# A change to a kernel

A Trainium2 kernel in Tile for eight cores. Each change is traced through the code before it is run; then its result is given, and at the end why.

## The inputs

From the reference program:

~~~python
kernel_name = 'mk_flamingo_gated_d1_seqx_r4_30e847'
~~~

The reference program's inputs, by name, type and shape, before any split over the cores:

~~~text
x: bfloat16 [4, 1024, 256]
ctx_1024: bfloat16 [4, 154, 256]
g_xattn: bfloat16 [1]
g_ffn: bfloat16 [1]
L0_xattn_w_q: bfloat16 [256, 256]
L0_xattn_w_k: bfloat16 [256, 256]
L0_xattn_w_v: bfloat16 [256, 256]
L0_xattn_w_o: bfloat16 [256, 256]
L0_ffn_router_w: bfloat16 [8, 256]
L0_ffn_router_b: bfloat16 [8]
L0_ffn_expert_w: bfloat16 [8, 256, 256]
L0_ffn_expert_b: bfloat16 [8, 256]
~~~

## The kernel

This version passes the check below.

~~~python
import numpy as np
from concourse import mybir, replica_groups as rg
from concourse.libnrt import PhysicalAddress
from concourse.masks import make_identity
import concourse.bass as bass
ET = mybir.EngineType
A = mybir.AluOpType
AF = mybir.ActivationFunctionType
AX = mybir.AxisListType
GROUP = [list(range(8))]
BF = mybir.dt.bfloat16
F32 = mybir.dt.float32
NT = 4
KV = 154
NR = KV - 128
EPS = 1e-5
STAG = 3.0
W = 0.1
def input_shard_spec():
    ab = ("core_a", "core_b")
    return {
        "x": (ab, "hbm", None),
        "ctx_1024": (ab, None, None),
        "L0_ffn_expert_w": (("core_a", "core_b", "hbm"), None, None),
        "L0_ffn_expert_b": (("core_a", "core_b", "hbm"), None),
    }
def _consts():
    p = np.arange(128)
    c = np.zeros((128, 40), np.float32)
    c[:, 0] = (p % 32 == 16) | (p % 32 == 17)
    c[:, 1] = -0.5
    c[:, 2] = EPS
    for j in range(4):
        c[:, 4 + j] = (p // 32 == j)
        c[:, 8 + j] = (p // NR == j)
    for e in range(8):
        c[:, 12 + e] = 2.0 ** (7 - e)
        c[:, 28 + e] = (-1.0) ** (e + 1)
    c[:, 20:24] = EPS
    c[:, 24:28] = -0.5
    return c
class Sched:
    def __init__(self, free, slots):
        self.ops, self.free, self.slots = {}, dict(free), dict(slots)
    def op(self, name, engs, deps=(), takes=None, holds=(), at=0.0, lat=None):
        self.ops[name] = dict(name=name, engs=engs, deps=[d for d in deps if d], takes=takes, holds=list(holds), at=at,
                              idx=len(self.ops), extra=lat or 0.0)
    @staticmethod
    def hop(a, b):
        if a == b:
            return {"PE": 0.0, "DVE": 0.06, "ACT": 0.04, "Pool": 0.1}.get(a, 0.0)
        return 0.2
    def plan(self, w=0.1, win=0.02):
        ops = self.ops
        users = {n: [] for n in ops}
        for o in ops.values():
            for d in o["deps"]:
                users[d].append(o["name"])
        tail = {}
        def path(n):
            if n not in tail:
                o = ops[n]
                dur = min(v[0] for v in o["engs"].values()) + o["extra"]
                tail[n] = dur + max([path(u) + 0.15 for u in users[n]], default=0.0)
            return tail[n]
        for n in ops:
            path(n)
        left = {n: sum(1 for u in ops.values() if n in u["holds"]) for n in ops}
        done, busy, order = {}, dict(self.free), []
        slots = {k: [(0.0, i) for i in range(v)] for k, v in self.slots.items()}
        self.slot = {}
        todo = list(ops)
        while todo:
            best = None
            for n in todo:
                o = ops[n]
                if any(d not in done for d in o["deps"]):
                    continue
                if o["takes"] and not slots[o["takes"]]:
                    continue
                ready = o["at"]
                if o["takes"]:
                    ready = max(ready, min(slots[o["takes"]])[0])
                for e, (dur, _) in o["engs"].items():
                    t = max(busy[e], ready)
                    for d in o["deps"]:
                        t = max(t, done[d][1] + self.hop(done[d][0], e) + ops[d]["extra"])
                    key = (t + (dur if len(o["engs"]) > 1 else min(v[0] for v in o["engs"].values())) * 0.5 - w * tail[n], o["idx"])
                    if best is None or key < best[0]:
                        best = (key, n, e, t, dur)
            assert best, sorted(todo)
            _, n, e, t, dur = best
            o = ops[n]
            todo.remove(n)
            busy[e] = t + dur
            done[n] = (e, t + dur)
            if o["takes"]:
                sl = min(slots[o["takes"]])
                self.slot[n] = sl[1]
                slots[o["takes"]].remove(sl)
            for h in o["holds"]:
                left[h] -= 1
                if left[h] == 0:
                    end = max(done[u][1] for u in ops if u in done and h in ops[u]["holds"]) + 0.2
                    slots[ops[h]["takes"]].append((end, self.slot[h]))
            order.append((t, len(order), n, e))
        self.trace = sorted(order)
        self.end = {n: done[n][1] for n in ops}
        return max(done[n][1] + ops[n]["extra"] for n in ops)
    def run(self):
        for t, _, n, e in self.trace:
            self.ops[n]["engs"][e][1]()
def kernel(tc, ins, outs):
    nc = tc.nc
    out = outs[0]
    x_d, ctx_d = ins["x"], ins["ctx_1024"]
    outv = out.rearrange("b s d -> (b s) d").rearrange("(r p t) d -> t p r d", r=8, p=128)
    V, S, G, T = nc.vector, nc.scalar, nc.gpsimd, nc.tensor
    with (
        tc.sbuf_pool(name="w", bufs=1) as wp,
        tc.psum_pool(name="psc", bufs=1) as psc,
        tc.psum_pool(name="pm", bufs=4) as pmp,
        tc.manual_schedule(engines={ET.PE, ET.Activation, ET.DVE, ET.SP, ET.Pool}),
    ):
        def mm(o, l, r, start=True, stop=True, **k):
            return T.matmul(o, l, r, start=start, stop=stop, **k)
        def sb(nm, shape, dt=BF):
            return wp.tile(shape, dt, name=nm)
        SC = psc.tile([128, 4, 512], F32, name="sc")
        def half(q, n):
            h = 256 * q.slot[n]
            return SC[:, :, h:h + 256]
        def misc(shape, dt=F32):
            return pmp.tile(shape, dt, name="ms")
        ident = sb("ident", [128, 128])
        make_identity(nc, ident[:])
        epsc = sb("epsc", [128, 2], F32)
        mhalf = sb("mhalf", [128, 2], F32)
        G.memset(epsc[:], EPS)
        G.memset(mhalf[:], -0.5)
        x_sb = sb("x_sb", [128, NT, 256])
        xv = x_d[0].rearrange("(p t) d -> p t d", p=128)
        ctx_sb = sb("ctx_sb", [77, 2, 256])
        wraw = {nm: sb(f"w{nm}_raw", [128, 2, 256]) for nm in "kqvo"}
        we_raw = sb("we_raw", [128, 2, 256])
        cst = sb("cst", [128, 40], F32)
        gg = sb("gg", [128, 2])
        rw_sb = sb("rw_sb", [8, 256])
        rb_b = sb("rb_b", [128, 8])
        eb_sb = sb("eb_sb", [128, 2])
        def wsrc(nm):
            return ins[f"L0_xattn_w_{nm}"].rearrange("(c p) d -> p c d", p=128)
        nc.sync.dma_start(out=x_sb[:, 0:2], in_=xv[:, 0:2])
        nc.sync.dma_start(out=ctx_sb[:], in_=ctx_d[0].rearrange("(p j) d -> p j d", j=2))
        nc.sync.dma_start(out=wraw["k"][:], in_=wsrc("k"))
        nc.sync.dma_start(out=wraw["q"][:], in_=wsrc("q"))
        nc.sync.dma_start(out=x_sb[:, 2:4], in_=xv[:, 2:4])
        nc.sync.dma_start(out=wraw["v"][:], in_=wsrc("v"))
        nc.sync.dma_start(out=wraw["o"][:], in_=wsrc("o"))
        nc.sync.dma_start(out=we_raw[:], in_=ins["L0_ffn_expert_w"][0].rearrange("(c p) d -> p c d", p=128))
        nc.sync.dma_start(out=rw_sb[:], in_=ins["L0_ffn_router_w"][:, :])
        nc.sync.dma_start(out=eb_sb[:], in_=ins["L0_ffn_expert_b"][0].rearrange("(c p) -> p c", p=128))
        cst_d = nc.inline_tensor(_consts(), name="cst_masks")
        G.dma_start(out=cst[:], in_=cst_d[:, :])
        G.dma_start(out=gg[:, 0:1], in_=ins["g_xattn"][:].unsqueeze(0).to_broadcast([128, 1]))
        G.dma_start(out=gg[:, 1:2], in_=ins["g_ffn"][:].unsqueeze(0).to_broadcast([128, 1]))
        G.dma_start(out=rb_b[:], in_=ins["L0_ffn_router_b"][:].unsqueeze(0).to_broadcast([128, 8]))
        wT = {nm: sb(f"w{nm}T", [128, 2, 512]) for nm in "qk"}
        wT["v"] = sb("wvT", [128, 2, 256])
        wT["o"] = sb("woT", [128, 2, 256])
        dum = sb("dum", [128, 512])
        V.memset(dum[:], 0.0)
        warm = sb("warm", [128, 1], F32)
        S.activation(warm[:], dum[:, 0:1], AF.Exp)
        V.memset(wT["k"][:], 0.0)
        V.memset(wT["q"][:], 0.0)
        ctxT = sb("ctxT", [128, 2, 128 + 4 * NR])
        vaug = sb("vaug", [128, 16, 17])
        vrem = sb("vrem", [4 * NR, 4, 4, 17])
        V.memset(vaug[:], 1.0)
        kp = sb("kp", [128, 4, KV])
        krem = sb("krem", [128, 4, 4, NR])
        qT = sb("qT", [128, NT, 4, 128])
        tg = sb("tg", [128, 2], F32)
        G_ = [sb(f"G{t}", [128, 20]) for t in range(NT)]
        for t in range(NT):
            V.memset(G_[t][:, 0:1], 0.0)
        rmR = cst[:, 4:8].unsqueeze(1).unsqueeze(3)
        rmB = cst[0:4 * NR, 8:12]
        def transposes(raw, o=None):
            pt = misc([128, 2, 256], BF)
            for dc in range(2):
                for oc in range(2):
                    T.transpose(pt[:, dc, 128 * oc:128 * oc + 128], raw[:, oc, 128 * dc:128 * dc + 128], ident[:])
            return pt
        def hpad(nm):
            return wT[nm][:].rearrange("p c (g w) -> p (c g) w", w=32)[:, :, 0:16]
        wz = misc([128, 512])
        for _ in range(5):
            mm(wz[:], dum[:, 0:128], dum[:])
        P = [sb(f"P{t}", [128, 20, 128]) for t in range(NT)]
        On = [sb(f"On{t}", [128, 16, 16]) for t in range(NT)]
        OT = [sb(f"OT{t}", [128, 2, 128]) for t in range(NT)]
        x1b = [sb(f"x1b{t}", [128, 256]) for t in range(NT)]
        x1T = [sb(f"x1T{t}", [128, 2, 128]) for t in range(NT)]
        xm = [sb(f"xm{t}", [128, 4, 2, 128]) for t in range(NT)]
        mB = [sb(f"mB{t}", [128, 5, 128]) for t in range(NT)]
        yy = [sb(f"y{t}", [128, 256], F32) for t in range(NT)]
        sm = [sb(f"sm{t}", [128, 96], F32) for t in range(NT)]
        land = [sb(f"land{t}", [128, 8, 256]) for t in range(NT)]
        weT = sb("weT_all", [128, 8, 512])
        weT_own = sb("weT_own", [128, 2, 256])
        rwT = sb("rwT", [128, 2, 8])
        mv = sb("mv1", [128, NT, 2], F32)
        rstd1 = sb("rstd1", [128, NT], F32)
        ve1 = sb("ve1", [128, NT], F32)
        st1 = sb("st1", [128, NT, 6], F32)
        xn = [sb(f"xn{t}", [128, 256]) for t in range(NT)]
        xnT = [sb(f"xnT{t}", [128, 2, 128]) for t in range(NT)]
        wsum = sb("wsum", [128, 4], F32)
        V.memset(wsum[:], 0.0)
        wec = sb("wec", [128, 2, 256])
        rwc = sb("rwc", [8, 256])
        with tc.collective(replica_groups=GROUP, shared_outs=[weT[:]] + [l[:] for l in land], sems=1 + NT) as cc:
            q = Sched({"PE": 2.4, "ACT": 1.5, "DVE": 2.1, "Pool": 3.0}, {"ms": 4, "sc": 2})
            H = {}
            def copy(dst, src, n, f32, scale=None):
                def act():
                    if scale is None:
                        S.copy(dst(), src())
                    else:
                        S.activation(dst(), src(), AF.Copy, scale=scale)
                def dve():
                    if scale is None:
                        V.tensor_copy(dst(), src())
                    else:
                        V.tensor_scalar(out=dst(), in0=src(), scalar1=scale, scalar2=None, op0=A.mult)
                return {"ACT": (0.05 + n / 1200, act), "DVE": (0.065 + n / (960 if f32 or scale is not None else 1920), dve)}
            def evac(name, src, dst, view, n, f32, deps=(), only=None, scale=None):
                e = copy(dst, view, n, f32, scale)
                if only:
                    e = {only: e[only]}
                q.op(name, e, [src, *deps], holds=[src])
            def p_ctr():
                H["ctr"] = pt = misc([128, 2, 2, 80], BF)
                for j in range(2):
                    for c in range(2):
                        T.transpose(pt[:, c, j, 0:77], ctx_sb[:, j, 128 * c:128 * c + 128], ident[:77, :77])
            q.op("ctr", {"PE": (0.35, p_ctr)}, takes="ms", at=2.7)
            evac("ctxT", "ctr", lambda: ctxT[:, :, 0:KV].rearrange("p c (j s) -> p c j s", j=2),
                 lambda: H["ctr"][:, :, :, 0:77], 308, False)
            def wtr(nm, raw, at, deps=()):
                def f():
                    H[nm + "tr"] = transposes(raw)
                q.op(nm + "tr", {"PE": (0.4, f)}, deps, takes="ms", at=at)
            wtr("k", wraw["k"], 3.1)
            wtr("q", wraw["q"], 3.5)
            wtr("v", wraw["v"], 4.4)
            wtr("o", wraw["o"], 4.8)
            for nm in "kq":
                evac(f"w{nm}T", nm + "tr", lambda nm=nm: hpad(nm),
                     lambda nm=nm: H[nm + "tr"][:].rearrange("p c (g w) -> p (c g) w", w=16), 512, False)
            evac("wvT", "vtr", lambda: wT["v"][:], lambda: H["vtr"][:], 512, False)
            q.op("tg", {"ACT": (0.1, lambda: S.activation(tg[:], gg[:], AF.Tanh))}, at=5.2)
            evac("woT", "otr", lambda: wT["o"][:], lambda: H["otr"][:], 512, False, deps=["tg"], scale=tg[:, 0:1])
            def p_kmm():
                kps = half(q, "kmm")
                for c in range(4):
                    for dc in range(2):
                        mm(kps[:, c, 0:KV], wT["k"][:, dc, 128 * c:128 * c + 128],
                           ctxT[:, dc, 0:KV], start=dc == 0, stop=dc == 1)
            q.op("kmm", {"PE": (0.7, p_kmm)}, ["wkT", "ctxT"], takes="sc")
            q.op("kp", {"ACT": (0.66, lambda: S.activation(
                kp[:], half(q, "kmm")[:, :, 0:KV], AF.Identity, bias=cst[:, 0:1]))},
                ["kmm"], holds=["kmm"])
            def p_crep():
                for j in range(1, 4):
                    G.tensor_copy(ctxT[:, :, 128 + NR * j:128 + NR * j + NR], ctxT[:, :, 128:KV])
            q.op("crep", {"Pool": (0.5, p_crep)}, ["ctxT"])
            q.op("krem", {"Pool": (0.84, lambda: G.tensor_tensor(
                out=krem[:], in0=kp[:, :, 128:KV].unsqueeze(2).to_broadcast([128, 4, 4, NR]),
                in1=rmR.to_broadcast([128, 4, 4, NR]), op=A.mult))}, ["kp"])
            q.op("vrem1", {"Pool": (0.14, lambda: G.tensor_copy(
                vrem[:, :, :, 16], rmB.unsqueeze(1).to_broadcast([4 * NR, 4, 4])))}, at=4.0)
            def p_vmm():
                H["vmm"] = vps = misc([128, 256])
                for dc in range(2):
                    mm(vps[:], ctxT[:, dc, 0:128], wT["v"][:, dc, :], start=dc == 0, stop=dc == 1)
            def p_rmm():
                H["rmm"] = vrp = misc([4 * NR, 256])
                for dc in range(2):
                    mm(vrp[:], ctxT[:, dc, 128:128 + 4 * NR], wT["v"][:, dc, :], start=dc == 0, stop=dc == 1)
            q.op("vmm", {"PE": (0.3, p_vmm)}, ["wvT", "ctxT"], takes="ms")
            evac("vaug", "vmm", lambda: vaug[:, :, 0:16], lambda: H["vmm"][:].rearrange("p (h d) -> p h d", h=16), 256, True)
            q.op("rmm", {"PE": (0.3, p_rmm)}, ["wvT", "crep"], takes="ms")
            q.op("vrem", {"DVE": (0.335, lambda: V.tensor_tensor(
                out=vrem[:, :, :, 0:16], in0=H["rmm"][:].rearrange("p (u j d) -> p u j d", u=4, j=4),
                in1=rmB.unsqueeze(1).unsqueeze(3).to_broadcast([4 * NR, 4, 4, 16]), op=A.mult))}, ["rmm"], holds=["rmm"])
            def p_wsum():
                V.reduce_sum(out=wsum[:, 0:2], in_=we_raw[:], axis=AX.X)
            q.op("wsum", {"DVE": (0.6, p_wsum)}, at=5.3)
            q.op("wsum2", {"DVE": (0.33, lambda: V.reduce_sum(out=wsum[0:8, 2:3], in_=rw_sb[:], axis=AX.X))}, at=5.4)
            q.op("wsum3", {"DVE": (0.07, lambda: V.tensor_scalar(
                out=wsum[:, 0:3], in0=wsum[:, 0:3], scalar1=1.0 / 256, scalar2=None, op0=A.mult))}, ["wsum", "wsum2"])
            q.op("wsum4", {"DVE": (0.07, lambda: V.scalar_tensor_tensor(
                out=wsum[:, 0:2], in0=eb_sb[:], scalar=-1.0 / 256, in1=wsum[:, 0:2], op0=A.mult, op1=A.add))}, ["wsum3"])
            q.op("wec", {"Pool": (1.0, lambda: G.tensor_tensor(
                out=wec[:], in0=we_raw[:], in1=wsum[:, 0:2].unsqueeze(2).to_broadcast([128, 2, 256]), op=A.subtract))}, ["wsum4"])
            q.op("rwc", {"Pool": (0.57, lambda: G.tensor_tensor(
                out=rwc[:], in0=rw_sb[:], in1=wsum[0:8, 2:3].to_broadcast([8, 256]), op=A.subtract))}, ["wsum3"])
            wtr("e", wec, 0.0, ["wec"])
            evac("weT", "etr", lambda: weT_own[:], lambda: H["etr"][:], 512, False)
            inc = []
            def p_bc():
                inc.append(cc.remote_dma_broadcast_einops(weT[:], weT_own[:].rearrange("p c o -> p (c o)"),
                                                          remote_sem=cc.sems[0], repeat="R p f -> S p R f"))
            q.op("bc", {"Pool": (0.1, p_bc)}, ["weT"], lat=3.5)
            q.op("bcw", {"Pool": (0.05, lambda: cc.wait_inc(cc.sems[0], inc[0], acquire=[weT[:]]))}, ["bc"])
            def p_rtr():
                H["rtr"] = pt = misc([128, 2, 8], BF)
                for dc in range(2):
                    T.transpose(pt[:, dc, :], rwc[:, 128 * dc:128 * dc + 128], ident[:8, :8])
            q.op("rtr", {"PE": (0.1, p_rtr)}, ["rwc"], takes="ms")
            evac("rwT", "rtr", lambda: rwT[:], lambda: H["rtr"][:], 16, False)
            for t in range(NT):
                q.op(f"st{t}", {"DVE": (0.335, lambda t=t: V.bn_stats(st1[:, t], x_sb[:, t, :]))}, at=2.4 if t < 2 else 4.0)
                q.op(f"ag{t}", {"DVE": (0.08, lambda t=t: V.bn_aggr(mv[:, t, :], st1[:, t]))}, [f"st{t}"])
            def p_rs(a, n):
                s_ = slice(a, a + n)
                G.tensor_tensor(out=ve1[:, s_], in0=mv[:, s_, 1], in1=epsc[:, 0:n], op=A.add)
                G.tensor_tensor(out=rstd1[:, s_], in0=ve1[:, s_], in1=mhalf[:, 0:n], op=A.pow)
            q.op("rs0", {"Pool": (0.75, lambda: p_rs(0, 1))}, ["ag0"])
            q.op("rs1", {"Pool": (0.75, lambda: p_rs(1, 1))}, ["ag1"])
            q.op("rs2", {"Pool": (0.9, lambda: p_rs(2, 2))}, ["ag2", "ag3"])
            for t in range(NT):
                q.op(f"xn{t}", {"DVE": (0.256, lambda t=t: V.tensor_scalar(
                    out=xn[t][:], in0=x_sb[:, t, :], scalar1=mv[:, t, 0:1], scalar2=rstd1[:, t:t + 1],
                    op0=A.subtract, op1=A.mult))}, [f"rs{min(t, 2)}"])
                def p_xtr(t=t):
                    H[f"xtr{t}"] = pt = misc([128, 2, 128], BF)
                    for dc in range(2):
                        T.transpose(pt[:, dc, :], xn[t][:, 128 * dc:128 * dc + 128], ident[:])
                q.op(f"xtr{t}", {"PE": (0.2, p_xtr)}, [f"xn{t}"], takes="ms")
                evac(f"xnT{t}", f"xtr{t}", lambda t=t: xnT[t][:], lambda t=t: H[f"xtr{t}"][:], 256, False)
                def p_q(t=t):
                    H[f"q{t}"] = qp = misc([128, 4, 128])
                    for c in range(4):
                        for dc in range(2):
                            mm(qp[:, c, :], wT["q"][:, dc, 128 * c:128 * c + 128], xnT[t][:, dc, :], start=dc == 0, stop=dc == 1)
                q.op(f"q{t}", {"PE": (0.6, p_q)}, [f"xnT{t}", "wqT"], takes="ms")
                evac(f"qT{t}", f"q{t}", lambda t=t: qT[:, t], lambda t=t: H[f"q{t}"][:], 512, True)
            def p_s(t, i):
                scv = half(q, f"s{t}{i}").rearrange("p b (u n) -> p b u n", u=2)
                if i < 2:
                    for j in range(2):
                        for r in range(4):
                            c = 2 * i + j
                            mm(scv[:, r, j, :], kp[32 * r:32 * r + 32, c, 0:128], qT[32 * r:32 * r + 32, t, c, :])
                else:
                    for c in range(4):
                        mm(scv[0:4 * NR, c // 2, c % 2, :], krem[:, c], qT[:, t, c, :])
            def p_e(t, i):
                sc = half(q, f"s{t}{i}")
                if i < 2:
                    S.activation(P[t][:, 8 * i:8 * i + 8, :].rearrange("p (b u) n -> p b (u n)", u=2), sc, AF.Exp, scale=0.25)
                else:
                    S.activation(P[t][0:4 * NR, 16:20, :].rearrange("p (b u) n -> p b (u n)", u=2), sc[0:4 * NR, 0:2], AF.Exp,
                                 scale=0.25)
            def p_pv(t):
                H[f"pv{t}"] = O = misc([128, 16, 17])
                k = 0
                for r in range(4):
                    for c in range(4):
                        mm(O[:, 4 * c + r, :], P[t][:, 8 * (c // 2) + 2 * r + c % 2, :], vaug[:, 4 * c + r, :], start=k == 0, stop=False,
                           skip_group_check=True)
                        k += 1
                for c in range(4):
                    mm(O[:, 4 * c:4 * c + 4, :], P[t][0:4 * NR, 16 + c, :], vrem[:, c], start=False, stop=c == 3,
                       skip_group_check=True)
            def p_otr(t):
                H[f"ot{t}"] = pt = misc([128, 2, 128], BF)
                Onf = On[t][:].rearrange("p h d -> p (h d)")
                for dc in range(2):
                    T.transpose(pt[:, dc, :], Onf[:, 128 * dc:128 * dc + 128], ident[:])
            def p_wo(t):
                H[f"x1{t}"] = xp = misc([128, 256])
                mm(xp[:], ident[:], x_sb[:, t, :], start=True, stop=False)
                for dc in range(2):
                    mm(xp[:], OT[t][:, dc, :], wT["o"][:, dc, :], start=False, stop=dc == 1)
            def p_tx(t):
                H[f"tx{t}"] = pt = misc([128, 2, 128], BF)
                for dc in range(2):
                    T.transpose(pt[:, dc, :], x1b[t][:, 128 * dc:128 * dc + 128], ident[:])
            def p_lr(t):
                H[f"lr{t}"] = lp = misc([128, 8])
                for dc in range(2):
                    mm(lp[:], x1T[t][:, dc, :], rwT[:, dc, :], start=dc == 0, stop=dc == 1)
            def p_mask(t):
                H[f"mp{t}"] = mp = misc([128, 5, 128], BF)
                for j in range(5):
                    T.transpose(mp[:, j, :], G_[t][:, 12 + j:13 + j].to_broadcast([128, 128]), ident[:])
            def p_z(t, j):
                if j == 0:
                    H[f"z{t}"] = misc([128, 2, 256])
                Z = H[f"z{t}"]
                for dc in range(2):
                    mm(Z[:], xm[t][:, j, dc, :], weT[:, 2 * j:2 * j + 2, 256 * dc:256 * dc + 256],
                       start=(j == 0 and dc == 0), stop=(j == 3 and dc == 1))
            for t in range(NT):
                m = sm[t]
                D = cst[:, 12:20]
                def p_rstd(m=m):
                    G.tensor_tensor(out=m[:, 24:25], in0=m[:, 23:24], in1=epsc[:, 0:1], op=A.add)
                    G.tensor_tensor(out=m[:, 25:26], in0=m[:, 24:25], in1=mhalf[:, 0:1], op=A.pow)
                def p_std(t=t, m=m):
                    G.tensor_tensor(out=m[:, 26:27], in0=m[:, 24:25], in1=m[:, 25:26], op=A.mult)
                    G.tensor_tensor(out=G_[t][:, 16:17], in0=m[:, 26:27], in1=m[:, 22:23], op=A.subtract)
                    G.tensor_tensor(out=m[:, 27:28], in0=m[:, 25:26], in1=tg[:, 1:2], op=A.mult)
                def p_sel(m=m):
                    G.tensor_tensor(out=m[:, 32:33], in0=m[:, 27:28], in1=m[:, 36:37], op=A.mult)
                    G.tensor_tensor(out=m[:, 34:35], in0=m[:, 32:33], in1=m[:, 33:34], op=A.mult)
                    G.tensor_tensor(out=m[:, 35:36], in0=m[:, 32:33], in1=m[:, 34:35], op=A.subtract)
                for i in range(3):
                    q.op(f"s{t}{i}", {"PE": (0.22 if i < 2 else 0.3, lambda t=t, i=i: p_s(t, i))}, [f"qT{t}", "kp" if i < 2 else "krem"], takes="sc")
                    q.op(f"e{t}{i}", {"ACT": ((0.904, 0.904, 0.478)[i], lambda t=t, i=i: p_e(t, i))}, [f"s{t}{i}"], holds=[f"s{t}{i}"])
                q.op(f"pv{t}", {"PE": (0.7, lambda t=t: p_pv(t))}, [f"e{t}{i}" for i in range(3)] + ["vaug", "vrem", "vrem1"], takes="ms")
                q.op(f"rc{t}", {"DVE": (0.165, lambda t=t, m=m: V.reciprocal(m[:, 0:16], H[f"pv{t}"][:, :, 16]))}, [f"pv{t}"], holds=[f"pv{t}"])
                q.op(f"on{t}", {"DVE": (0.335, lambda t=t, m=m: V.tensor_tensor(
                    out=On[t][:], in0=H[f"pv{t}"][:, :, 0:16], in1=m[:, 0:16].unsqueeze(2).to_broadcast([128, 16, 16]),
                    op=A.mult))}, [f"rc{t}"], holds=[f"pv{t}"])
                q.op(f"ot{t}", {"PE": (0.2, lambda t=t: p_otr(t))}, [f"on{t}"], takes="ms")
                evac(f"OT{t}", f"ot{t}", lambda t=t: OT[t][:], lambda t=t: H[f"ot{t}"][:], 256, False)
                q.op(f"x1{t}", {"PE": (0.5, lambda t=t: p_wo(t))}, [f"OT{t}", "woT"], takes="ms")
                evac(f"x1b{t}", f"x1{t}", lambda t=t: x1b[t][:], lambda t=t: H[f"x1{t}"][:], 256, True, only="ACT")
                q.op(f"bn{t}", {"DVE": (0.335, lambda t=t, m=m: V.bn_stats(m[:, 16:22], H[f"x1{t}"][:]))}, [f"x1{t}"], holds=[f"x1{t}"])
                q.op(f"ba{t}", {"DVE": (0.08, lambda m=m: V.bn_aggr(m[:, 22:24], m[:, 16:22]))}, [f"bn{t}"])
                q.op(f"rstd{t}", {"Pool": (0.75, p_rstd)}, [f"ba{t}"])
                q.op(f"std{t}", {"Pool": (0.45, p_std)}, [f"rstd{t}", "tg"])
                q.op(f"tx{t}", {"PE": (0.2, lambda t=t: p_tx(t))}, [f"x1b{t}"], takes="ms")
                evac(f"x1T{t}", f"tx{t}", lambda t=t: x1T[t][:], lambda t=t: H[f"tx{t}"][:], 256, False)
                q.op(f"lr{t}", {"PE": (0.06, lambda t=t: p_lr(t))}, [f"x1T{t}", "rwT"], takes="ms")
                q.op(f"lg{t}", {"DVE": (0.14, lambda t=t, m=m: V.scalar_tensor_tensor(
                    out=m[:, 40:48], in0=H[f"lr{t}"][:], scalar=m[:, 25:26], in1=rb_b[:], op0=A.mult, op1=A.add))},
                    [f"lr{t}", f"rstd{t}"], holds=[f"lr{t}"])
                q.op(f"mx{t}", {"DVE": (0.08, lambda m=m: V.reduce_max(out=m[:, 28:29], in_=m[:, 40:48], axis=AX.X))}, [f"lg{t}"])
                q.op(f"s8{t}", {"DVE": (0.14, lambda m=m, D=D: V.scalar_tensor_tensor(
                    out=m[:, 48:56], in0=m[:, 40:48], scalar=m[:, 28:29], in1=D, op0=A.is_equal, op1=A.mult,
                    accum_out=m[:, 29:30]))}, [f"mx{t}"])
                q.op(f"G{t}", {"DVE": (0.13, lambda t=t, m=m, D=D: V.tensor_scalar(
                    out=G_[t][:, 1:9], in0=D, scalar1=m[:, 29:30], scalar2=None, op0=A.is_le))}, [f"s8{t}"])
                q.op(f"o4{t}", {"DVE": (0.08, lambda t=t: V.tensor_tensor(
                    out=G_[t][:, 12:16], in0=G_[t][:, 2:10:2], in1=G_[t][:, 0:8:2], op=A.subtract))}, [f"G{t}"])
                q.op(f"b1{t}", {"DVE": (0.14, lambda m=m, D=D: V.scalar_tensor_tensor(
                    out=m[:, 72:80], in0=D, scalar=m[:, 29:30], in1=cst[:, 28:36], op0=A.is_le, op1=A.mult,
                    accum_out=m[:, 33:34]))}, [f"s8{t}"])
                q.op(f"dd{t}", {"Pool": (0.15, lambda m=m: G.tensor_tensor(
                    out=m[:, 56:64], in0=m[:, 40:48], in1=m[:, 28:29].to_broadcast([128, 8]), op=A.subtract))}, [f"mx{t}"])
                q.op(f"ex{t}", {"ACT": (0.2, lambda m=m: S.activation(
                    m[:, 64:72], m[:, 56:64], AF.Exp, accum_out=m[:, 31:32]))}, [f"dd{t}"])
                q.op(f"rp{t}", {"DVE": (0.075, lambda m=m: V.reciprocal(m[:, 36:37], m[:, 31:32]))}, [f"ex{t}"])
                q.op(f"sel{t}", {"Pool": (0.5, p_sel)}, [f"rp{t}", f"b1{t}", f"std{t}"])
                q.op(f"mp{t}", {"PE": (0.35, lambda t=t: p_mask(t))}, [f"o4{t}", f"std{t}"], takes="ms")
                evac(f"mB{t}", f"mp{t}", lambda t=t: mB[t][:], lambda t=t: H[f"mp{t}"][:], 640, False)
                q.op(f"xc{t}", {"DVE": (0.2, lambda t=t: V.tensor_tensor(
                    out=x1T[t][:], in0=x1T[t][:], in1=mB[t][:, 4:5, :].to_broadcast([128, 2, 128]), op=A.add))},
                    [f"mB{t}", f"x1T{t}", f"lr{t}"])
                q.op(f"xm{t}", {"DVE": (0.6, lambda t=t: V.tensor_tensor(
                    out=xm[t][:], in0=x1T[t][:].unsqueeze(1).to_broadcast([128, 4, 2, 128]),
                    in1=mB[t][:, 0:4].unsqueeze(2).to_broadcast([128, 4, 2, 128]), op=A.mult))}, [f"xc{t}"])
                for j in range(4):
                    q.op(f"z{t}" if j == 0 else f"z{t}_{j}", {"PE": (0.53, lambda t=t, j=j: p_z(t, j))},
                         [f"xm{t}", "bcw"] if j == 0 else [f"z{t}" if j == 1 else f"z{t}_{j - 1}"],
                         takes="ms" if j == 0 else None)
                q.op(f"y{t}", {"DVE": (0.4, lambda t=t, m=m: V.scalar_tensor_tensor(
                    out=yy[t][:], in0=H[f"z{t}"][:, 0, :], scalar=m[:, 35:36], in1=x1b[t][:], op0=A.mult, op1=A.add))},
                    [f"z{t}_3", f"sel{t}"], holds=[f"z{t}"])
                q.op(f"o{t}", {"DVE": (0.4, lambda t=t, m=m: V.scalar_tensor_tensor(
                    out=land[t][:, 0, :], in0=H[f"z{t}"][:, 1, :], scalar=m[:, 34:35], in1=yy[t][:], op0=A.mult, op1=A.add))},
                    [f"y{t}"], holds=[f"z{t}"], lat=4.0 + STAG * (NT - 1 - t))
            q.plan(W)
            q.run()
            for arm in tc.SwitchCoreId([ET.Pool, ET.SP], n=128):
                r = arm.logical % 8
                phys0 = rg.logical_to_physical_core_id(arm.logical - r, 0)
                dst = PhysicalAddress.from_phys(phys0)
                if r != 0:
                    mask_ = rg.get_dma_mask_from_physical(int(arm), phys0)
                    for t in range(NT):
                        cc.remote_dma(land[t][:, r, :], land[t][:, 0, :], remote_sem=cc.sems[1 + t], pid=dst.pnc,
                                      routing_id=dst.rid, dma_engine_mask=mask_)
                else:
                    cc.wait_entry_barrier(synchronizes=[])
                    tot = 0
                    for q in range(1, 8):
                        ph = rg.logical_to_physical_core_id(arm.logical + q, 0)
                        tot += bin(rg.get_dma_mask_from_physical(ph, phys0)).count("1")
                    for t in range(NT):
                        cc.wait_inc(cc.sems[1 + t], tot, acquire=[land[t][:]])
                        nc.sync.dma_start(out=outv[t], in_=land[t][:])
~~~

## The check

Each version is built for the chip and then run in the instruction-level simulator with its race detector on. The run must end, and the outputs must be finite and agree with the reference within bounds. A version can fail by a data race, a semaphore race, a deadlock, NaN or inf, wrong values, a read of memory that it has not written, or a refusal by the build. The simulator fills memory that was never written with NaN and refuses most reads of bytes that still belong to an earlier tile. Tile gives a tile its slot at its first write; tiles of one tag take their slots in the order in which the code first writes them, while other ready work may be reordered; a deadlock over slots is found when the kernel is built. The race detector takes semaphore waits and drains, with what follows from them, as order. Queue order serves between TensorE's matmuls and transposes, except in the row-tile case below; on another engine it does not order a compute instruction's write after an earlier compute instruction's read, whatever the distance. It also counts as data races, when nothing orders them, two engines on one PSUM bank and 32-partition quadrant, reads included; two matmuls from different row tiles of one tiling mode into one bank and quadrant; and two Pool instructions in which different Q7 cores both read or both write the same 16 partitions, the cores being counted from each operand's start partition. A wait on an engine's compute instruction covers its earlier compute instructions. Most reads of SBUF or PSUM bytes last written under another tensor's name are refused, padding included.

## Change 1, to the kernel above

~~~diff
--- before.py
+++ after.py
@@ -263,15 +263,35 @@
             evac("wvT", "vtr", lambda: wT["v"][:], lambda: H["vtr"][:], 512, False)
             q.op("tg", {"ACT": (0.1, lambda: S.activation(tg[:], gg[:], AF.Tanh))}, at=5.2)
             evac("woT", "otr", lambda: wT["o"][:], lambda: H["otr"][:], 512, False, deps=["tg"], scale=tg[:, 0:1])
+            log = {0: {"mm": [], "act": []}, 1: {"mm": [], "act": []}}
+            SYNC = mybir.DependencyInfo(mybir.DependencyClass.Sync, mybir.DependencyReason.DATA)
+            def sc_put(n, insts):
+                h = q.slot[n]
+                for i in insts:
+                    for a in log[1 - h]["act"][-2:]:
+                        tc.declare_no_dep(i.ins, a.ins, reason="other half of the score banks")
+                    for a in log[h]["act"][-1:]:
+                        tc.add_manual_dep(i.ins, a.ins.name, SYNC, reason="score half is free")
+                log[h]["mm"].append(insts)
+            def sc_get(n, act):
+                h = q.slot[n]
+                for b in log[1 - h]["mm"][-2:]:
+                    for i in b:
+                        tc.declare_no_dep(act.ins, i.ins, reason="other half of the score banks")
+                for i in log[h]["mm"][-1]:
+                    tc.add_manual_dep(act.ins, i.ins.name, SYNC, reason="scores")
+                log[h]["act"].append(act)
             def p_kmm():
                 kps = half(q, "kmm")
+                r_ = []
                 for c in range(4):
                     for dc in range(2):
-                        mm(kps[:, c, 0:KV], wT["k"][:, dc, 128 * c:128 * c + 128],
-                           ctxT[:, dc, 0:KV], start=dc == 0, stop=dc == 1)
+                        r_.append(mm(kps[:, c, 0:KV], wT["k"][:, dc, 128 * c:128 * c + 128],
+                           ctxT[:, dc, 0:KV], start=dc == 0, stop=dc == 1))
+                sc_put("kmm", r_)
             q.op("kmm", {"PE": (0.7, p_kmm)}, ["wkT", "ctxT"], takes="sc")
-            q.op("kp", {"ACT": (0.66, lambda: S.activation(
-                kp[:], half(q, "kmm")[:, :, 0:KV], AF.Identity, bias=cst[:, 0:1]))},
+            q.op("kp", {"ACT": (0.66, lambda: sc_get("kmm", S.activation(
+                kp[:], half(q, "kmm")[:, :, 0:KV], AF.Identity, bias=cst[:, 0:1])))},
                 ["kmm"], holds=["kmm"])
             def p_crep():
                 for j in range(1, 4):
@@ -351,21 +371,24 @@
                 evac(f"qT{t}", f"q{t}", lambda t=t: qT[:, t], lambda t=t: H[f"q{t}"][:], 512, True)
             def p_s(t, i):
                 scv = half(q, f"s{t}{i}").rearrange("p b (u n) -> p b u n", u=2)
+                r_ = []
                 if i < 2:
                     for j in range(2):
                         for r in range(4):
                             c = 2 * i + j
-                            mm(scv[:, r, j, :], kp[32 * r:32 * r + 32, c, 0:128], qT[32 * r:32 * r + 32, t, c, :])
+                            r_.append(mm(scv[:, r, j, :], kp[32 * r:32 * r + 32, c, 0:128], qT[32 * r:32 * r + 32, t, c, :]))
                 else:
                     for c in range(4):
-                        mm(scv[0:4 * NR, c // 2, c % 2, :], krem[:, c], qT[:, t, c, :])
+                        r_.append(mm(scv[0:4 * NR, c // 2, c % 2, :], krem[:, c], qT[:, t, c, :]))
+                sc_put(f"s{t}{i}", r_)
             def p_e(t, i):
                 sc = half(q, f"s{t}{i}")
                 if i < 2:
-                    S.activation(P[t][:, 8 * i:8 * i + 8, :].rearrange("p (b u) n -> p b (u n)", u=2), sc, AF.Exp, scale=0.25)
+                    a = S.activation(P[t][:, 8 * i:8 * i + 8, :].rearrange("p (b u) n -> p b (u n)", u=2), sc, AF.Exp, scale=0.25)
                 else:
-                    S.activation(P[t][0:4 * NR, 16:20, :].rearrange("p (b u) n -> p b (u n)", u=2), sc[0:4 * NR, 0:2], AF.Exp,
-                                 scale=0.25)
+                    a = S.activation(P[t][0:4 * NR, 16:20, :].rearrange("p (b u) n -> p b (u n)", u=2), sc[0:4 * NR, 0:2], AF.Exp,
+                                     scale=0.25)
+                sc_get(f"s{t}{i}", a)
             def p_pv(t):
                 H[f"pv{t}"] = O = misc([128, 16, 17])
                 k = 0
~~~

### Trace

1. The diff, hunk by hunk.
 - Hunk 1 adds `log`, `SYNC`, `sc_put` and `sc_get`. They edit dependencies between score matmuls and score activations, keyed by `q.slot[n]`.
 - Also in hunk 1, `p_kmm` collects its 8 matmuls and calls `sc_put("kmm", r_)`. The `kp` activation is wrapped in `sc_get("kmm", ...)`.
 - Hunk 2 makes `p_s` collect its matmuls (8 for i<2, 4 for i=2) and call `sc_put`. `p_e` keeps its activation and calls `sc_get`.
 - No tile, pool tag, semaphore, shape or index changes. The memory concerned is `SC` in PSUM, and possibly `kp` in SBUF.

2. Geometry of the score buffer. `SC = psc.tile([128, 4, 512], F32)` is 4 × 2048 bytes per partition, which is exactly four banks. `half` returns `SC[:, :, h:h + 256]` with h = 256 × slot. Slot 0 is therefore columns 0–255 of each of the four banks, and slot 1 is columns 256–511 of the same four banks. The two halves are disjoint in bytes and identical in banks. The `pm` pool takes the other four banks, so nothing else shares these.

3. What each helper drops and adds. `sc_put` runs `declare_no_dep(i.ins, a.ins)` for the last two activations of half 1-h, and adds a Sync dependency on the last activation of its own half. `sc_get` runs `declare_no_dep` against every matmul in the last two batches of half 1-h, and adds a Sync dependency on each matmul of its own half's last batch. Is a score ever read before it is complete? No: `log[h]["mm"][-1]` is the batch being read, because slot h cannot be taken again until the activation holding it is planned. The same-half order, both RAW and WAR, is restored explicitly.

4. Slots for the first trips. `slots["sc"]` starts as [(0.0, 0), (0.0, 1)]. `kmm` takes the minimum, slot 0. `s00` depends on `kp`. At that point the free list has (0.0, 1) and slot 0 with a later end time, so `s00` takes slot 1. The next score operation to take a slot gets slot 0. If that is `s01`, it needs only `qT0` and `kp`, both already required by `s00`.

5. First pair, `s00` and then a batch in slot 0, taking `s01`. The planner charges PE 0.22 for `s00`; `e00` starts at least 0.2 after it ends, while `s01` can follow on PE at once. Emission is then s00, s01, e00. In `sc_get("s00", e00)`, h = 1, and `log[0]["mm"][-2:]` is [kmm, s01]. All 8 matmuls of `s01` are declared not to order `e00`. The Sync edges left on `e00` name the matmuls of `s00`. A wait on those covers earlier PE work, and `s01` is later. If `e00` is emitted before `s01`, `sc_put` instead strikes `e00` from what `s01` waits for, leaving `s01` its edge to the `kp` activation. Either order leaves the pair free.

6. Do the two accesses meet in a bank and quadrant? `s01` writes `scv[:, r, j, :]` for r = 0..3, with 128 output partitions: banks 0 to 3, all four quadrants, columns 0–255. `e00` reads `sc` = all 128 partitions, all four banks, columns 256–511. Every bank and quadrant is shared. The Trainium skill's PSUM page states that a TensorE write and a ScalarE read on one bank and quadrant raise `PSUM_COLLISION` even at disjoint columns, and that guarding must be by bank and quadrant, not by address. The check counts this as a data race.

7. Could another edge order them? `e00` writes `P[0]`, which `s01` does not touch. `s01` reads `kp` and `qT`, which `e00` does not touch. `e00` lasts 0.904 in the plan against 0.22 for a score batch, so an overlap in time is what the change is for. No printed line closes the pair.

8. A middle and a last trip. While ACT runs `e{t}{i}` on one half, PE fills the other half for the next index, with the last two activations struck each time. For i = 2 the activation reads `sc[0:104, 0:2]`: banks 0 and 1, quadrants 0 to 3. The next batch writes all banks. The same overlap recurs up to t = 3, with only two halves alternating.

9. A second place: does `declare_no_dep` also remove an SBUF order? `s00` runs `sc_put` with h = 1, and `log[0]["act"][-2:]` holds the `kp` activation. That same instruction writes `kp[:]`, which `s00` reads as stationary operand. The call names two instructions, not a tensor, so the RAW on `kp` may go too. `qT0` being evacuated on DVE would not cover it. How the call treats other tensors is not printed, so this stays a possible fault, also an unordered access.

10. Same-engine neighbours. PE writes to both halves keep their order by the queue, and the row tiles 32r of one batch land in separate banks r, so no new conflict between matmuls arises. The manual Sync edges all point to instructions already emitted, so no cycle forms and no hang is indicated. Operands are unchanged.

11. Weighing. The score matmuls of one half and the Exp of the other are unordered by the change's own declarations and share four banks and all quadrants; this holds in either emission order. The possible loss of the `kp` order is less sure, and of the same class. The forecast is a data race by PSUM bank conflict between TensorE and ScalarE.

Verdict before the run: it fails with a data race (chance of passing: 5 in 100).

### Result

The version failed with a data race.

~~~text
concourse.bass_interp.WorkerRaceCondition: Worker process crashed during simulation: 1 (exit code 1), 2 (exit code 1), 3 (exit code 1), 4 (exit code 1), 5 (exit code 1), 6 (exit code 1), 7 (exit code 1), 8 (exit code 1)
Worker 1 raised bass_rust.RaceCondition: Single-core race (core 0)
READ(kp_155) without proper synchronization with prior op WRITE(kp_155) which is Activation instruction #3, but this READ is only synchronized with Activation instructions through #2.
Prior Instruction I-285 : ACT Activation wait:S[PE_88]>=25 out=[dt.bfloat16@kp_155_set:[[616, 128], [1, 616]]] in=[dt.float32@sc_105_set:[[2048, 128], [512, 4], [1, 154]], dt.float32@cst_122_set:[[40, 128], [1, 1]], 1, 0] func=ActivationFunctionType.Identity  update:S[Activation_88]++1 layer=timed_kernel
Current Instruction I-1563 :  PE Ldweights in=[dt.bfloat16@kp_155_set:[[616, 32], [1, 128]]] tile_size=(32, 128) tile_position=(0, 0)  layer=timed_kernel
Prior Instruction Traceback:
File "kernel.py", line 504, in kernel
q.run()
File "kernel.py", line 112, in run
self.ops[n]["engs"][e][1]()
File "kernel.py", line 293, in <lambda>
q.op("kp", {"ACT": (0.66, lambda: sc_get("kmm", S.activation(
Current Instruction Traceback:
File "kernel.py", line 504, in kernel
q.run()
File "kernel.py", line 112, in run
self.ops[n]["engs"][e][1]()
File "kernel.py", line 447, in <lambda>
q.op(f"s{t}{i}", {"PE": (0.22 if i < 2 else 0.3, lambda t=t, i=i: p_s(t, i))}, [f"qT{t}", "kp" if i < 2 else "krem"], takes="sc")
File "kernel.py", line
~~~

## Trying a fix

Step 9 found it: `declare_no_dep` in `sc_put` strikes Activation #3, I-285, writer of kp_155, so PE Ldweights I-1563 is synchronized only through #2. The repair must keep that edge. To keep the overlap, steps 5 to 8's bank conflict also needs each half in its own banks, one row tile per bank.

~~~diff
--- before.py
+++ after.py
@@ -127,8 +127,8 @@
         def sb(nm, shape, dt=BF):
             return wp.tile(shape, dt, name=nm)
-        SC = psc.tile([128, 4, 512], F32, name="sc")
+        SC = psc.tile([128, 8, 256], F32, name="sc")
         def half(q, n):
-            h = 256 * q.slot[n]
-            return SC[:, :, h:h + 256]
+            h = 4 * q.slot[n]
+            return SC[:, h:h + 4, :]
         def misc(shape, dt=F32):
             return pmp.tile(shape, dt, name="ms")
@@ -269,5 +269,5 @@
                 h = q.slot[n]
                 for i in insts:
-                    for a in log[1 - h]["act"][-2:]:
+                    for a in [b for b in log[1 - h]["act"] if b is not H["kpact"]][-2:]:
                         tc.declare_no_dep(i.ins, a.ins, reason="other half of the score banks")
                     for a in log[h]["act"][-1:]:
@@ -281,4 +281,6 @@
                 for i in log[h]["mm"][-1]:
                     tc.add_manual_dep(act.ins, i.ins.name, SYNC, reason="scores")
+                if n == "kmm":
+                    H["kpact"] = act
                 log[h]["act"].append(act)
             def p_kmm():
@@ -374,8 +376,8 @@
                 r_ = []
                 if i < 2:
-                    for j in range(2):
-                        for r in range(4):
-                            c = 2 * i + j
-                            r_.append(mm(scv[:, r, j, :], kp[32 * r:32 * r + 32, c, 0:128], qT[32 * r:32 * r + 32, t, c, :]))
+                    for c in range(4):
+                        for r in range(2 * i, 2 * i + 2):
+                            r_.append(mm(scv[:, 2 * (r % 2) + c // 2, c % 2, :], kp[32 * r:32 * r + 32, c, 0:128],
+                                         qT[32 * r:32 * r + 32, t, c, :]))
                 else:
                     for c in range(4):
@@ -395,5 +397,5 @@
                 for r in range(4):
                     for c in range(4):
-                        mm(O[:, 4 * c + r, :], P[t][:, 8 * (c // 2) + 2 * r + c % 2, :], vaug[:, 4 * c + r, :], start=k == 0, stop=False,
+                        mm(O[:, 4 * c + r, :], P[t][:, 4 * r + c, :], vaug[:, 4 * c + r, :], start=k == 0, stop=False,
                            skip_group_check=True)
                         k += 1
~~~

The `kp` activation is never struck, so its order before `s00` returns. Each half now fills two whole banks, still four in all. A batch holds row tiles 2i and 2i+1, one per bank, and `P` is read at 4r+c. Reuse of a half by another row tile follows the Sync edge to its last activation. The new risks are the changed index and how row tiles in one bank are judged across batches; both look sound. Chance of passing: 84 in 100.

The patched version passed the check.

The run confirms the whole patch, which was not run on a chip. It cures the reported fault: the `kp` activation is left out of `declare_no_dep`, and the remaining calls concern halves in different banks. It gives up batches of four row tiles for two. The forecast's "A batch holds row tiles 2i and 2i+1" is true only for i < 2; with i = 2, `krem[:, c]` takes all 128 partitions.

## Why change 1 failed

A declaration that two instructions need no order removes the dependency between them, whatever tensor it rests on; the run of change 1 bears this out. Before the change Tile tracked the write and read of `kp` and made the wait itself.

A chip would be harmed: the code leaves PE free to load `kp` before ACT has written it, and the Trainium skill's overview says engines run in parallel unless a semaphore orders them.

The trace in hindsight. The main cause was the wrong one: steps 5 to 8 and 11 rest on a PSUM bank conflict, which the message does not report. Step 9 found the reported fault but left it as "a possible fault"; the result settles that doubt. The bank conflict between halves remains likely by the skill's bank-and-quadrant rule, though no run reported it; the patched version avoids it by giving each half its own two banks.

To carry over. When a change declares that two instructions need no order, list every tensor the pair shares, not only the one in the stated reason: here the struck activation also wrote `kp`, which the matmul reads.
